# A change to a kernel

A Trainium2 kernel in Tile. Each change is traced through the code before it is run; then its result is given, and at the end why.

## The inputs

From the reference program:

~~~python
kernel_name = 'mk_seq_postln_d2_jaxref_r8_99eb1a'
~~~

The reference program's inputs, by name, type and shape:

~~~text
L0_attn_x: float32 [2, 1024, 128]
L0_attn_Wq: float32 [512, 128]
L0_attn_Wk: float32 [512, 128]
L0_attn_Wv: float32 [1024, 128]
L0_attn_Wg: float32 [1024, 128]
L0_attn_Wo: float32 [128, 1024]
L0_attn_gn_weight: float32 [1024]
L0_attn_gn_bias: float32 [1024]
L0_ffn_norm1_w: float32 [128]
L0_ffn_norm2_w: float32 [128]
L0_ffn_Wq: float32 [128, 128]
L0_ffn_Wdkv: float32 [64, 128]
L0_ffn_Wuk: float32 [128, 64]
L0_ffn_Wuv: float32 [128, 64]
L0_ffn_Wo: float32 [128, 128]
L0_ffn_ln_g: float32 [64]
L0_ffn_ln_b: float32 [64]
L0_ffn_gate_w: float32 [4, 128]
L0_ffn_gate_b: float32 [4]
L0_ffn_W1: float32 [4, 512, 128]
L0_ffn_b1: float32 [4, 512]
L0_ffn_W2: float32 [4, 128, 512]
L0_ffn_b2: float32 [4, 128]
L1_attn_Wq: float32 [128, 128]
L1_attn_bq: float32 [128]
L1_attn_Wk: float32 [128, 128]
L1_attn_bk: float32 [128]
L1_attn_Wv: float32 [128, 128]
L1_attn_bv: float32 [128]
L1_attn_Wo: float32 [128, 128]
L1_ffn_weight: float32 [128, 128]
~~~

## The kernel

This version passes the check below. Parts that the changes do not touch are left out, as marked.

~~~python
from contextlib import ExitStack
import concourse.bass as bass
import concourse.tile as tile
from concourse import mybir
from concourse.masks import make_causal_mask, make_identity
from concourse._compat import with_exitstack
F32 = mybir.dt.float32
AF = mybir.ActivationFunctionType
ALU = mybir.AluOpType
AX = mybir.AxisListType
PSUM = bass.MemoryType.PSUM
P = 128
B, T = 2, 1024
BT = 512
NB = T // BT
NC = BT // P
RH, RD, RV = 8, 64, 128
NG, GH, HD = 4, 4, 8
HW = 32
ONE, NEG0, NEG1 = 8, 9, 10
NE, FF = 4, 512
NF = FF // P
NEG = -1.0e9
NH = NG * GH
VW = HD + 1
VN = (NH - 1) * VW + HW
AHEAD = 11
def _columns(*parts):
    at, out = 0, {}
    for name, n in parts:
        out[name] = (at, n)
        at += n
    return out, at
R_CONST, R_CONST_N = _columns(
    ("cs", 2 * T), ("decay", RH * P), ("gq", RH // 2 * P), ("gk", RH), ("gc", RH // 2)
)
R_W, R_W_N = _columns(
    ("wq", 512), ("wqs", 512), ("wk", 512), ("wks", 512), ("wg", 1024), ("wv", 1024), ("wo", 1024)
)
COLS, COLS_N = _columns(
    ("gn_w", RH), ("gn_b", RH), ("norm1", 1), ("norm2", 1), ("ln_g", 1), ("ln_b", 1),
    ("b1", NE * NF), ("bq", NG), ("bk", NG),
    ("one", 1), ("q_first", 1), ("q_last", 1), ("k_first", 1), ("k_last", 1),
)
M_W, M_W_N = _columns(
    ("wq", 512), ("wqs", 512), ("wdkv", 64), ("wo", 128), ("gate", NE), ("w1", NE * FF), ("w2", NE * FF)
)
M_K, M_K_N = _columns(("wuk", 512), ("wuks", 512), ("wuv", 128))
L_W, L_W_N = _columns(("wq", 512), ("wk", 512), ("wv", 128), ("wo", 128), ("wt", 128))
ROWS, ROWS_N = _columns(("b2", NE * P), ("gate_b", NE), ("bv", P))
@with_exitstack
def block_kernel(
    ctx: ExitStack,
    tc: tile.TileContext,
    x: bass.AP,
    r_const: bass.AP,
    r_w: bass.AP,
    cols: bass.AP,
    m_const: bass.AP,
    m_w: bass.AP,
    m_k: bass.AP,
    l_w: bass.AP,
    rows: bass.AP,
    out: bass.AP,
):
    nc = tc.nc
# ... lines 67 to 80 stand in the diff
    make_identity(nc, ident)
    causal = const.tile([P, BT], F32, name="causal")
    nc.gpsimd.memset(causal, 0.0)
    make_causal_mask(nc, causal[:, BT - P :], mask_val=-1.0e30)
    nhalf = const.tile([P, 16], F32, name="nhalf")
    nc.gpsimd.memset(nhalf, -0.5)
    ones = const.tile([P, P], F32, name="ones")
    nc.gpsimd.memset(ones, 1.0)
    rank = const.tile([P, NE], F32, name="rank")
    for e in range(NE):
        nc.gpsimd.memset(rank[:, e : e + 1], float(NE - e))
    def dims(j):
        return slice(j * HW, j * HW + HD)
    def dense_rows(j):
        return slice(j * HD * NG, (j + 1) * HD * NG)
    cols_sb = const.tile([P, COLS_N], F32, name="cols_sb")
    nc.scalar.dma_start(out=cols_sb, in_=cols)
    def col(name, i=0, rows_=P):
        at, _ = COLS[name]
        return cols_sb[:rows_, at + i : at + i + 1]
    def rstd(var, n, eps, mult=1.0):
        r = small.tile([P, n], F32, tag=f"rstd{n}", name="rstd")
        nc.gpsimd.tensor_scalar(r, var, mult, eps, ALU.mult, ALU.add)
        nc.gpsimd.tensor_tensor(r, r, nhalf[:, :n], ALU.pow)
        return r
    def moments(parts):
        n = len(parts)
        st = small.tile([P, n, 6], F32, tag=f"st{n}", name="st")
        mv = small.tile([P, n, 2], F32, tag=f"mv{n}", name="mv")
        for i, part in enumerate(parts):
# ... lines 111 to 123 stand in the diff
        rpo = rc.enter_context(tc.tile_pool(name="rpo", bufs=2, space=PSUM))
        racc = rc.enter_context(tc.tile_pool(name="racc", bufs=1, space=PSUM))
        rconst = rc.enter_context(tc.tile_pool(name="rconst", bufs=1))
        two = rc.enter_context(tc.tile_pool(name="r2", bufs=2))
        x_sb = {}
        def load_x(m):
            t = two.tile([P, NC, P], F32, tag="x", name=f"x_{m}", bufs=3)
            nc.sync.dma_start(
                out=t, in_=x[m * BT : (m + 1) * BT, :].rearrange("(c p) d -> p c d", p=P)
            )
            x_sb[m] = t
        load_x(0)
        rw = {}
        for i, (name, (at, n)) in enumerate(R_W.items()):
            rw[name] = rconst.tile([P, n], F32, name=f"r_{name}")
            (nc.sync, nc.scalar)[i % 2].dma_start(out=rw[name], in_=r_w[:, at : at + n])
            if i == 1:
                cs = rconst.tile([P, 2, T], F32, name="r_cs")
                at, n = R_CONST["cs"]
                cs_in = r_const[:, at : at + n].rearrange("p (a t) -> p a t", a=2)
                nc.gpsimd.dma_start(out=cs[:, :, :P], in_=cs_in[:, :, :P])
                at = n
                rest = rconst.tile([P, R_CONST_N - n], F32, name="r_rest")
                nc.gpsimd.dma_start(out=rest, in_=r_const[:, at:])
                nc.gpsimd.dma_start(out=cs[:, :, P:], in_=cs_in[:, :, P:])
# ... lines 149 to 155 stand in the diff
        for j in range(GH):
            nc.sync.dma_start(
                out=mcs[dense_rows(j), :],
                in_=m_const[dims(j), :].unsqueeze(1).to_broadcast([HD, NG, 2 * T]),
            )
        mw = load(m_w, {n: M_W[n] for n in M_W if n not in ("w1", "w2")}, P, nc.sync, "m")
        mk = load(m_k, M_K, 64, nc.sync, "mk")
        lw = load(l_w, L_W, P, nc.sync, "l")
        bias = {}
        for name in ("bq", "bk"):
            at, _ = COLS[name]
            bias[name] = const.tile([P, 1], F32, name=f"dense_{name}")
            for j in range(GH):
                nc.sync.dma_start(out=bias[name][dense_rows(j), :], in_=cols[dims(j), at : at + NG])
        rowb = const.tile([P, ROWS_N], F32, name="rowb")
        nc.gpsimd.dma_start(out=rowb, in_=rows.partition_broadcast(P))
        def row(name):
            at, n = ROWS[name]
            return rowb[:, at : at + n]
        def dense_weights():
            for got, names, prefix in (
                (mw, ("wq", "wqs"), "m"), (mk, ("wuk", "wuks"), "m"), (lw, ("wq", "wk"), "l")
            ):
                for name in names:
                    full = got[name].rearrange("p (g j w) -> p j w g", j=GH, w=HW)
                    dense = const.tile([full.shape[0], P], F32, name=f"{prefix}_dense_{name}")
                    nc.gpsimd.tensor_copy(
                        dense.rearrange("p (j d g) -> p j d g", j=GH, d=HD), full[:, :, :HD, :]
                    )
                    got[name] = dense
        def const_of(name):
            at, n = R_CONST[name]
            at -= R_CONST["cs"][1]
            return rest[:, at : at + n]
# ... lines 190 to 193 left out
        wo = rw["wo"].rearrange("p (h f) -> p h f", h=RH)
        wv = rconst.tile([P, RH, RV], F32, name="r_wvc")
# ... lines 196 to 204 left out
        RG = RH // 2
# ... lines 206 to 211 left out
        xT, qT, kT, qd, sg, v, res, mv, pout, state, on = ({} for _ in range(11))
        def transpose_x(n):
# ... lines 214 to 216 left out
            tp = rbank("xT_ps")
# ... lines 218 to 220 left out
        def rotary(n, w, ws, dst, tag):
            pr = rwide("pr")
# ... lines 223 to 225 left out
            at = n % per_seq * P
            tt = two.tile([P, 2, RG, P], F32, tag="rope", name="rope")
# ... lines 228 to 230 left out
            dst[n] = two.tile([P, RG, P], F32, tag=tag, name=tag)
# ... lines 232 to 235 left out
        def gate(n):
            pg = rwide("pg")
# ... lines 238 to 241 left out
        def values(n):
            pv = rwide("pv")
# ... lines 244 to 252 left out
        def scores(n):
            psc = rwide("psc")
            for g in range(RG):
                for a in range(2):
                    rws = slice(a * RD, (a + 1) * RD)
# ... lines 258 to 264 left out
            if not opens(n):
                for g in range(RG):
                    for a in range(2):
                        rws = slice(a * RD, (a + 1) * RD)
# ... lines 269 to 308 left out
        def group_norm(n):
            sq = two.tile([P, 2, RG, P], F32, tag="sq", name="sq")
# ... lines 311 to 337 left out
        def output(n, og):
            py = rbank("py")
# ... lines 340 to 343 left out
            if c == 0:
                res[m] = two.tile([P, NC, P], F32, tag="res", name="res")
                mv[m] = small.tile([P, NC, 2], F32, tag="mv4", name="mv4")
# ... lines 347 to 358 left out
        with tc.manual_schedule():
# ... lines 360 to 364 left out
            gate(0)
# ... lines 366 to 368 left out
            for n in range(n_chunks + 1):
# ... lines 370 to 383 left out
                if nxt:
                    rotary(n + 1, "wq", "wqs", qT, "qT")
                if before:
                    affine(n - 1, pt, og, range(4, RH))
                    nc.vector.tensor_tensor(og, og, sg[n - 1], ALU.mult)
                if n + 2 < n_chunks:
                    transpose_x(n + 2)
                if nxt:
                    rotary(n + 1, "wk", "wks", kT, "kT")
                    decayed_q(n + 1)
                    gate(n + 1)
                if now:
                    normal(n, r)
                if block:
                    layer_norm(*block)
                    block = None
                if before:
                    block = output(n - 1, og)
                if nxt:
                    values(n + 1)
# ... lines 404 to 662 stand in the diff
            pg[:, : NC * NE].rearrange("p (c e) -> p c e", e=NE),
            row("gate_b").unsqueeze(1).to_broadcast([P, NC, NE]),
            ALU.add,
# ... lines 666 to 799 stand in the diff
    inv = (f4(1.0) / np.power(f4(10000.0), np.arange(half, dtype=f4) / f4(half))).astype(f4)
    ang = np.arange(n_pos, dtype=f4)[:, None] * inv[None, :]
    return np.cos(ang, dtype=f4), np.sin(ang, dtype=f4)
def _constants():
    import numpy as np
    f4 = np.float32
    c, s = _rotary(T, RD // 2)
    cs = np.zeros((2, RD // 32, 2, 32, T), f4)
    cs[0] = c.T
    cs[1, :, 0] = -s.T
# ... lines 810 to 814 left out
    scale = RD**-0.5
    decay = np.where(rel >= 0, gamma[:, None, None] ** np.maximum(rel, 0), 0.0) * scale
    decay = decay.reshape(RH // 2, 2, P, P).transpose(2, 1, 0, 3)
    gq = gamma[:, None] ** (n + 1.0) * scale
# ... lines 819 to 823 left out
    c, s = _rotary(T, HD // 2)
    m = np.zeros((2, GH, HW, T), f4)
    m[0, :, : HD // 2] = m[0, :, HD // 2 : HD] = c.T
    m[1, :, : HD // 2] = -s.T
    m[1, :, HD // 2 : HD] = s.T
    m_const = m.reshape(2, P, T).transpose(1, 0, 2).reshape(P, 2 * T)
    marks = np.zeros((GH, HW, 5), f4)
    marks[:, ONE, 0] = 1.0
    marks[:, NEG0, 1] = 1.0
    marks[:, NEG1, 2] = 1.0
    marks[:, NEG1, 3] = NEG * HD**0.5
    marks[:, NEG0, 4] = NEG * HD**0.5
    return r_const, m_const, marks.reshape(P, 5)
def _laid_out(i):
# ... lines 838 to 847 left out
        for name, (at, w) in pack.items():
# ... lines 849 to 860 left out
    m_w = joined(M_W, M_W_N, {
# ... lines 862 to 889 left out
def kernel(**inputs):
# ... lines 891 to 896 left out
    for name, a in laid.items():
        arrays[f"in_{name}"] = np.ascontiguousarray(a)
        args.append(nc.dram_tensor(f"in_{name}", a.shape, F32, kind="ExternalInput").ap())
    args.append(nc.dram_tensor("out_0", (B * T, P), F32, kind="ExternalOutput").ap())
# ... lines 901 to 904 left out
~~~

## The check

Each version is built for the chip and then run in the instruction-level simulator with its race detector on. The run must end, and the outputs must be finite and agree with the reference within bounds. A version can fail by a data race, a semaphore race, a deadlock, NaN or inf, wrong values, a read of memory that it has not written, or a refusal by the build. The simulator fills memory that was never written with NaN and refuses most reads of bytes that still belong to an earlier tile. Tile gives a tile its slot at its first write; tiles of one tag take their slots in the order in which the code first writes them, while other ready work may be reordered; a deadlock over slots is found when the kernel is built. The race detector takes semaphore waits and drains, with what follows from them, as order. Queue order serves between TensorE's matmuls and transposes, except in the row-tile case below; on another engine it does not order a compute instruction's write after an earlier compute instruction's read, whatever the distance. It also counts as data races, when nothing orders them, two engines on one PSUM bank and 32-partition quadrant, reads included; two matmuls from different row tiles of one tiling mode into one bank and quadrant; and two Pool instructions in which different Q7 cores both read or both write the same 16 partitions, the cores being counted from each operand's start partition. A wait on an engine's compute instruction covers its earlier compute instructions. Most reads of SBUF or PSUM bytes last written under another tensor's name are refused, padding included.

## Change 1, to the kernel above

~~~diff
--- before.py
+++ after.py
@@ -67,14 +67,6 @@
     const = ctx.enter_context(tc.tile_pool(name="const", bufs=1))
     keep = ctx.enter_context(tc.tile_pool(name="keep", bufs=1))
     small = ctx.enter_context(tc.tile_pool(name="small", bufs=4))
-    pools = {}
-    def open_banks(stack):
-        pools["ps"] = stack.enter_context(tc.tile_pool(name="ps", bufs=3, space=PSUM))
-        pools["po"] = stack.enter_context(tc.tile_pool(name="po", bufs=2, space=PSUM))
-    def wide(name):
-        return pools["ps"].tile([P, 2, BT], F32, tag="wide", name=name)
-    def bank(name):
-        return pools["po"].tile([P, BT], F32, tag="bank", name=name)
     def mm(o, lhsT, rhs, start=True, stop=True):
         nc.tensor.matmul(o, lhsT, rhs, start=start, stop=stop)
     ident = const.tile([P, P], F32, name="ident")
@@ -111,13 +103,6 @@
             nc.vector.bn_stats(st[:, i, :], part)
             nc.vector.bn_aggr(mv[:, i, :], st[:, i, :])
         return mv
-    def normalize(outs, parts, eps):
-        mv = moments(parts)
-        r = rstd(mv[:, :, 1], len(parts), eps)
-        for i, (o, part) in enumerate(zip(outs, parts)):
-            nc.vector.tensor_scalar(
-                o, part, mv[:, i, 0:1], r[:, i : i + 1], ALU.subtract, ALU.mult
-            )
     x1 = [[keep.tile([P, NC, P], F32, name=f"x1_{b}_{k}") for k in range(NB)] for b in range(B)]
     with ExitStack() as rc:
         rps = rc.enter_context(tc.tile_pool(name="rps", bufs=2, space=PSUM))
@@ -149,7 +134,8 @@
         def load(src, pack, n_rows, engine, prefix):
             got = {}
             for name, (at, n) in pack.items():
-                got[name] = const.tile([n_rows, n], F32, name=f"{prefix}_{name}")
+                pool = rconst if n == NH * HW else const
+                got[name] = pool.tile([n_rows, n], F32, name=f"{prefix}_{name}")
                 engine.dma_start(out=got[name], in_=src[:, at : at + n])
             return got
         mcs = const.tile([P, 2 * T], F32, name="mcs")
@@ -404,259 +390,151 @@
                 if n == 1:
                     dense_weights()
             layer_norm(*block)
+    x2 = x1
     late = ctx.enter_context(tc.tile_pool(name="late", bufs=1))
     for i, name in enumerate(("w1", "w2")):
         at, n = M_W[name]
         mw[name] = late.tile([P, n], F32, name=f"m_{name}")
-        (nc.sync, nc.scalar)[i].dma_start(out=mw[name], in_=m_w[:, at : at + n])
+    def load_experts():
+        for name in ("w1", "w2"):
+            at, n = M_W[name]
+            nc.sync.dma_start(out=mw[name], in_=m_w[:, at : at + n])
     v_aug = [late.tile([P, T // P, VN], F32, name=f"v_aug_{b}") for b in range(B)]
     def v_heads(b):
         return v_aug[b][:, :, : NH * VW].rearrange("p t (h w) -> p t h w", w=VW)
-    for b in range(B):
-        nc.gpsimd.memset(v_aug[b], 0.0)
-        nc.gpsimd.memset(v_heads(b)[:, :, :, HD : HD + 1], 1.0)
-    zeros = late.tile([P, T], F32, name="zeros")
-    nc.gpsimd.memset(zeros, 0.0)
-    m_pad = [late.tile([P, NC, GH, HW], F32, name=f"m_pad_{i}") for i in range(2)]
-    for t in m_pad:
-        nc.gpsimd.memset(t, 0.0)
+    qT = [late.tile([P, NG, T], F32, name=f"qT_{b}") for b in range(B)]
+    kT = [late.tile([P, NG, T], F32, name=f"kT_{b}") for b in range(B)]
+    m_pad = late.tile([P, NC, GH, HW], F32, name="m_pad")
     o_tok = [[late.tile([P, NC, P], F32, name=f"o_tok_{b}_{k}") for k in range(NB)] for b in range(B)]
-    x2 = [[late.tile([P, NC, P], F32, name=f"x2_{b}_{k}") for k in range(NB)] for b in range(B)]
+    w3 = late.tile([P, P], F32, name="w3")
+    sc3 = late.tile([P, 3], F32, name="sc3")
+    ring = ctx.enter_context(tc.tile_pool(name="ring", bufs=1, space=PSUM))
+    work = ctx.enter_context(tc.tile_pool(name="work", bufs=2))
+    jobs_sb = ctx.enter_context(tc.tile_pool(name="jobs", bufs=1))
+    turn = [0]
+    def slot(name):
+        turn[0] += 1
+        return ring.tile([P, BT], F32, tag=f"b{turn[0] % 8}", name=name)
+    def hrows(j):
+        return slice(j * HW, (j + 1) * HW)
+    def block_of(k):
+        return slice(k * BT, (k + 1) * BT)
+    def flat(t):
+        return t.rearrange("p c d -> p (c d)")
     def transposed(src, name):
-        tp = bank(name)
+        tp = slot(name)
         for c in range(NC):
             nc.tensor.transpose(tp[:, c * P : (c + 1) * P], src[:, c, :], ident)
         return tp
-    def rmsnorm_T(work, src, weight):
-        sq = work.tile([P, NC, P], F32, tag="tmp", name="sq")
+    def by_tile(src, w, name):
+        py = slot(name)
+        n = w.shape[1]
+        for c in range(NC):
+            mm(py[:, c * n : (c + 1) * n], src[:, c * P : (c + 1) * P], w)
+        return py
+    def stats(parts):
+        mv = moments(parts)
+        return mv, rstd(mv[:, :, 1], len(parts), 1e-5)
+    def apply(outs, parts, mv, r):
+        for i, (o, part) in enumerate(zip(outs, parts)):
+            nc.vector.tensor_scalar(
+                o, part, mv[:, i, 0:1], r[:, i : i + 1], ALU.subtract, ALU.mult
+            )
+    def tiles(t):
+        return [t[:, c, :] for c in range(NC)]
+    def scratch(tag, name, shape=(P, NC, P)):
+        return jobs_sb.tile(list(shape), F32, tag=tag, name=name)
+    def rmsnorm_T(src, weight, got, lane=""):
+        sq = scratch(lane + "sq", "sq")
         nc.gpsimd.tensor_tensor(sq, src, src, ALU.mult)
+        yield 1
         ss = small.tile([P, NC], F32, tag="ss", name="ss")
         nc.vector.tensor_reduce(ss, sq, AX.X, ALU.add)
         r = rstd(ss, NC, 1e-6, 1.0 / P)
-        xn = work.tile([P, NC, P], F32, tag="xn", name="xn")
+        xn = scratch(lane + "xn", "xn")
         nc.gpsimd.tensor_tensor(xn, src, r.unsqueeze(2).to_broadcast([P, NC, P]), ALU.mult)
+        yield 2
         tp = transposed(xn, "xn_ps")
-        xnT = work.tile([P, BT], F32, tag="xnT", name="xnT")
-        nc.vector.tensor_scalar(xnT, tp, weight, None, ALU.mult)
-        return xnT
-    def attention(qT, kT, masked, scale):
-        stack = ExitStack()
-        ring = stack.enter_context(tc.tile_pool(name="ring", bufs=1, space=PSUM))
-        work = stack.enter_context(tc.tile_pool(name="awork", bufs=2))
-        esp = stack.enter_context(tc.tile_pool(name="es", bufs=3))
-        turn = [0]
-        def slot(name):
-            turn[0] += 1
-            return ring.tile([P, BT], F32, tag=f"b{turn[0] % 8}", name=name)
-        def hrows(j):
-            return slice(j * HW, (j + 1) * HW)
-        steps = [(b, k, g) for b in range(B) for k in range(NB) for g in range(NG)]
-        s_items, t_items = [], []
-        for i, (b, k, g) in enumerate(steps):
-            if masked:
-                s_items += [(i, c, half, BT) for half in range(k) for c in range(NC)]
-                s_items += [(i, c, k, (c + 1) * P) for c in reversed(range(NC))]
-                t_items += [(i, kt, max(0, kt * P - k * BT)) for kt in range((k + 1) * NC)]
-            else:
-                s_items += [(i, c, half, BT) for half in range(NB) for c in range(NC)]
-                t_items += [(i, kt, 0) for kt in range(T // P)]
-        s_last = {it[0]: n for n, it in enumerate(s_items)}
-        t_last = {it[0]: n for n, it in enumerate(t_items)}
-        parts, es, sums = {}, {}, {}
-        def score(item, heads):
-            i, c, half, n = item
-            b, k, g = steps[i]
-            q, kk = qT[b][:, g, :], kT[b][:, g, :]
-            tok = slice(k * BT + c * P, k * BT + (c + 1) * P)
-            if i not in parts:
-                parts[i] = small.tile([P, NC, GH, NB], F32, tag="parts", name="parts")
-            got = []
-            for j in heads:
-                sc = slot("sc")
-                rws = hrows(j)
-                mm(sc[:, :n], q[rws, tok], kk[rws, half * BT : half * BT + n])
-                got.append((j, sc))
-            return got
-        def maxima(item, got):
-            i, c, half, n = item
-            k = steps[i][1]
-            for j, sc in got:
-                part = parts[i][:, c, j, half : half + 1]
-                if masked and half == k:
-                    spare = work.tile([P, BT], F32, tag="spare", name="spare")
-                    nc.vector.tensor_tensor_reduce(
-                        out=spare[:, :n], in0=sc[:, :n], in1=causal[:, BT - n :], scale=1.0,
-                        scalar=-3.0e38, op0=ALU.add, op1=ALU.max, accum_out=part,
-                    )
+        got["xnT"] = scratch(lane + "xnT", "xnT", (P, BT))
+        nc.scalar.activation(got["xnT"], tp, AF.Identity, scale=weight)
+        yield 1
+    def padding(b):
+        if b == 0:
+            nc.gpsimd.memset(m_pad, 0.0)
+        nc.gpsimd.memset(v_aug[b], 0.0)
+        nc.gpsimd.memset(v_heads(b)[:, :, :, HD : HD + 1], 1.0)
+        for g in range(NG):
+            nc.gpsimd.memset(qT[b][:, g, :], 0.0)
+            nc.scalar.activation(
+                kT[b][:, g, :], mcs[:, :T], AF.Identity, bias=col("one"), scale=0.0
+            )
+            yield 0
+        for at, name in ((0, "q_first"), (T - 1, "q_last")):
+            t = qT[b][:, :, at]
+            nc.gpsimd.tensor_tensor(t, t, col(name).to_broadcast([P, NG]), ALU.add)
+        yield 1
+    def spread(dst, k, dense):
+        for j in range(GH):
+            nc.sync.dma_start(out=dst[dims(j), :, block_of(k)], in_=dense[dense_rows(j), :])
+    def mla_inputs(b, k, alone=False):
+        got = {}
+        yield from rmsnorm_T(x1[b][k], col("norm1"), got)
+        xnT = got["xnT"]
+        def rotary_dense(dst, w, ws, src, tag):
+            tt = scratch("mrope", "mrope", (P, 2, BT))
+            table = mcs.rearrange("p (a t) -> p a t", a=2)[:, :, block_of(k)]
+            for i, name in enumerate((w, ws)):
+                pr = slot("mpr")
+                mm(pr, name, src)
+                if alone:
+                    nc.vector.tensor_tensor(tt[:, i, :], pr, table[:, i, :], ALU.mult)
                 else:
-                    nc.vector.tensor_reduce(part, sc[:, :n], AX.X, ALU.max)
-        def shifts(i):
-            k = steps[i][1]
-            n_half = k + 1 if masked else NB
-            nc.vector.tensor_reduce(
-                m_pad[i % 2][:, :, :, ONE], parts[i][:, :, :, :n_half], AX.X, ALU.max, negate=True
-            )
-        def enter(i):
-            b, k, g = steps[i]
-            tp = slot("m_ps")
-            src = m_pad[i % 2].rearrange("p c j w -> p c (j w)")
-            for c in range(NC):
-                nc.tensor.transpose(tp[:, c * P : (c + 1) * P], src[:, c, :], ident)
-            blk = qT[b][:, g, k * BT : (k + 1) * BT]
-            nc.vector.tensor_tensor(blk, tp, blk, ALU.add)
-        def shifted(n_item, heads):
-            i, kt, lo = t_items[n_item]
-            b, k, g = steps[i]
-            q, kk = qT[b][:, g, :], kT[b][:, g, :]
-            n = BT - lo
-            if n_item not in es:
-                es[n_item] = esp.tile([P, GH, BT], F32, tag="es", name="es")
-            got = []
-            for j in heads:
-                sct = slot("sct")
-                rws = hrows(j)
-                mm(sct[:, :n], kk[rws, kt * P : (kt + 1) * P], q[rws, k * BT + lo : (k + 1) * BT])
-                got.append((j, sct))
-            return got
-        def exps(n_item, got):
-            i, kt, lo = t_items[n_item]
-            n = BT - lo
-            for j, sct in got:
-                nc.scalar.activation(es[n_item][:, j, :n], sct[:, :n], AF.Exp, scale=scale)
-        def bar(n_item):
-            i, kt, lo = t_items[n_item]
-            if masked and kt * P >= steps[i][1] * BT:
-                d = es[n_item][:, :, :P]
-                nc.gpsimd.affine_select(
-                    out=d, in_=d, pattern=[[0, GH], [1, P]], compare_op=ALU.is_ge, fill=0.0,
-                    base=0, channel_multiplier=-1,
-                )
-        def product(n_item):
-            i, kt, lo = t_items[n_item]
-            b, k, g = steps[i]
-            acc = slot("acc")
-            for j in range(GH):
-                at = (g * GH + j) * VW
-                mm(acc[hrows(j), lo:], v_aug[b][:, kt, at : at + HW], es[n_item][:, j, : BT - lo])
-            if kt == 0:
-                sums[i] = work.tile([P, BT], F32, tag="oT", name="oT")
-                nc.scalar.copy(sums[i], acc)
-            else:
-                part = work.tile([P, BT], F32, tag="part", name="part")
-                nc.scalar.copy(part[:, lo:], acc[:, lo:])
-                nc.gpsimd.tensor_tensor(sums[i][:, lo:], sums[i][:, lo:], part[:, lo:], ALU.add)
-        def finish(i):
-            b, k, g = steps[i]
-            tp = slot("o_ps")
-            for c in range(NC):
-                nc.tensor.transpose(tp[:, c * P : (c + 1) * P], sums[i][:, c * P : (c + 1) * P], ident)
-            tp = tp.rearrange("p (h w) -> p h w", w=HW)
-            rec = small.tile([P, NC * GH], F32, tag="rec", name="rec")
-            nc.vector.reciprocal(rec, tp[:, :, ONE])
-            nc.vector.tensor_tensor(
-                o_tok[b][k][:, :, g * GH * HD : (g + 1) * GH * HD].rearrange(
-                    "p c (j d) -> p c j d", d=HD
-                ),
-                tp[:, :, :HD].rearrange("p (c j) d -> p c j d", c=NC),
-                rec.rearrange("p (c j) -> p c j", c=NC).unsqueeze(3).to_broadcast([P, NC, GH, HD]),
-                ALU.mult,
-            )
-        n_items = len(s_items)
-        with tc.manual_schedule():
-            for tick in range(n_items + AHEAD + 4):
-                si = tick if tick < n_items else None
-                ti = tick - AHEAD if 0 <= tick - AHEAD < n_items else None
-                for s_heads, t_heads in (((0, 1), (2, 3)), ((2, 3), (0, 1))):
-                    got_s = score(s_items[si], s_heads) if si is not None else ()
-                    got_t = shifted(ti, t_heads) if ti is not None else ()
-                    if si is not None:
-                        maxima(s_items[si], got_s)
-                    if ti is not None:
-                        exps(ti, got_t)
-                if ti is not None:
-                    bar(ti)
-                if si is not None and s_last[s_items[si][0]] == si:
-                    shifts(s_items[si][0])
-                ai = tick - AHEAD - 1
-                if 0 <= ai < n_items:
-                    product(ai)
-                si = tick - 1
-                if 0 <= si < n_items and s_last[s_items[si][0]] == si:
-                    enter(s_items[si][0])
-                ai = tick - AHEAD - 3
-                if 0 <= ai < n_items and t_last[t_items[ai][0]] == ai:
-                    finish(t_items[ai][0])
-        stack.close()
-    def project(work, src, w, name):
+                    nc.scalar.copy(tt[:, i, :], pr)
+            if not alone:
+                nc.gpsimd.tensor_tensor(tt, tt, table, ALU.mult)
+            dense = scratch(tag, "dense", (P, BT))
+            engine = nc.vector if alone else nc.gpsimd
+            engine.tensor_tensor(dense, tt[:, 0, :], tt[:, 1, :], ALU.add)
+            spread(dst, k, dense)
+        pl = by_tile(xnT, mw["wdkv"], "pl")
+        plat = scratch("plat", "plat", (P, NC, 64))
+        nc.scalar.copy(flat(plat), pl[:, : NC * 64])
+        yield 1
+        mv, r = stats(tiles(plat))
+        rotary_dense(qT[b], mw["wq"], mw["wqs"], xnT, "sq")
+        yield 2
+        apply(tiles(plat), tiles(plat), mv, r)
+        yield 1
+        tp = slot("lat_ps")
+        for c in range(NC):
+            nc.tensor.transpose(tp[:64, c * P : (c + 1) * P], plat[:, c, :], ident)
+        latT = scratch("joT", "latT", (64, BT))
+        nc.scalar.activation(
+            latT, tp[:64, :], AF.Identity, bias=col("ln_b", 0, 64), scale=col("ln_g", 0, 64)
+        )
+        yield 1
+        pv = by_tile(latT, mk["wuv"], "mpv")
+        nc.scalar.copy(
+            v_heads(b)[:, k * NC : (k + 1) * NC, :, :HD],
+            pv.rearrange("p (c h d) -> p c h d", c=NC, d=HD),
+        )
+        rotary_dense(kT[b], mk["wuk"], mk["wuks"], latT, "xn")
+        yield 1
+    def project(src, w, name, got, tag):
         tp = transposed(src, f"{name}T_ps")
-        oT = work.tile([P, BT], F32, tag="oT", name=f"{name}T")
-        nc.vector.tensor_copy(oT, tp)
-        py = bank(f"{name}_ps")
-        for c in range(NC):
-            mm(py[:, c * P : (c + 1) * P], oT[:, c * P : (c + 1) * P], w)
-        return py
-    def flat(t):
-        return t.rearrange("p c d -> p (c d)")
-    def padding(qT, kT, barred):
-        for g in range(NG):
-            q, k = qT[:, g, :], kT[:, g, :]
-            nc.gpsimd.memset(q, 0.0)
-            nc.scalar.activation(k, zeros, AF.Identity, bias=col("one"))
-            if barred:
-                for t, at, name in (
-                    (q, 0, "q_first"), (q, T - 1, "q_last"), (k, 0, "k_first"), (k, T - 1, "k_last"),
-                ):
-                    nc.gpsimd.tensor_tensor(t[:, at : at + 1], t[:, at : at + 1], col(name), ALU.add)
-    def spread(dst, blk, dense):
-        for j in range(GH):
-            nc.sync.dma_start(out=dst[dims(j), :, blk], in_=dense[dense_rows(j), :])
-    def mla_inputs(work, b, qT, kT):
-        for k in range(NB):
-            blk = slice(k * BT, (k + 1) * BT)
-            xnT = rmsnorm_T(work, x1[b][k], col("norm1"))
-            if k == 0:
-                padding(qT, kT, False)
-            pl = bank("pl")
-            for c in range(NC):
-                mm(pl[:, c * 64 : (c + 1) * 64], xnT[:, c * P : (c + 1) * P], mw["wdkv"])
-            lat = work.tile([P, NC, 64], F32, tag="lat", name="lat")
-            normalize(
-                [lat[:, c, :] for c in range(NC)],
-                [pl[:, c * 64 : (c + 1) * 64] for c in range(NC)],
-                1e-5,
-            )
-            tp = bank("lat_ps")
-            for c in range(NC):
-                nc.tensor.transpose(tp[:64, c * P : (c + 1) * P], lat[:, c, :], ident)
-            latT = work.tile([64, BT], F32, tag="latT", name="latT")
-            nc.vector.tensor_scalar(
-                latT, tp[:64, :], col("ln_g", 0, 64), col("ln_b", 0, 64), ALU.mult, ALU.add
-            )
-            pv = bank("mpv")
-            for c in range(NC):
-                mm(pv[:, c * P : (c + 1) * P], latT[:, c * P : (c + 1) * P], mk["wuv"])
-            nc.scalar.copy(
-                v_heads(b)[:, k * NC : (k + 1) * NC, :, :HD],
-                pv.rearrange("p (c h d) -> p c h d", c=NC, d=HD),
-            )
-            for dst, w, ws, src in (
-                (qT, mw["wq"], mw["wqs"], xnT), (kT, mk["wuk"], mk["wuks"], latT)
-            ):
-                pr = wide("mpr")
-                mm(pr[:, 0, :], w, src)
-                mm(pr[:, 1, :], ws, src)
-                tt = work.tile([P, 2, BT], F32, tag="mrope", name="mrope")
-                nc.vector.tensor_tensor(
-                    tt, pr, mcs.rearrange("p (a t) -> p a t", a=2)[:, :, blk], ALU.mult
-                )
-                dense = work.tile([P, BT], F32, tag="dense", name="dense", bufs=4)
-                nc.vector.tensor_tensor(dense, tt[:, 0, :], tt[:, 1, :], ALU.add)
-                spread(dst, blk, dense)
-    def experts(work, b, k, xa):
-        xnT = rmsnorm_T(work, xa, col("norm2"))
-        pg = bank("pgate")
-        for c in range(NC):
-            mm(pg[:, c * NE : (c + 1) * NE], xnT[:, c * P : (c + 1) * P], mw["gate"])
+        oT = scratch(tag, f"{name}T", (P, BT))
+        nc.scalar.copy(oT, tp)
+        yield 1
+        got["py"] = by_tile(oT, w, f"{name}_ps")
+    def experts(b, k):
+        got = {}
+        yield from project(o_tok[b][k], mw["wo"], "mo", got, "e_xn")
+        xa = scratch("e_xa", "xa")
+        nc.vector.tensor_tensor(flat(xa), got["py"], flat(x1[b][k]), ALU.add)
+        yield 1
+        yield from rmsnorm_T(xa, col("norm2"), got, "e_")
+        xnT = got["xnT"]
+        pg = by_tile(xnT, mw["gate"], "pgate")
         lg = small.tile([P, NC, NE], F32, tag="lg", name="lg")
         nc.vector.tensor_tensor(
             lg,
@@ -666,134 +544,319 @@
         )
         top = small.tile([P, NC], F32, tag="top", name="top")
         oh = small.tile([P, NC, NE], F32, tag="oh", name="oh")
-        top_b = top.unsqueeze(2).to_broadcast([P, NC, NE])
         nc.vector.tensor_reduce(top, lg, AX.X, ALU.max)
-        nc.vector.tensor_tensor(oh, lg, top_b, ALU.is_equal)
+        nc.vector.tensor_tensor(oh, lg, top.unsqueeze(2).to_broadcast([P, NC, NE]), ALU.is_equal)
         nc.vector.tensor_tensor(oh, oh, rank.unsqueeze(1).to_broadcast([P, NC, NE]), ALU.mult)
         top2 = small.tile([P, NC], F32, tag="top2", name="top2")
         nc.vector.tensor_reduce(top2, oh, AX.X, ALU.max)
         nc.vector.tensor_tensor(oh, oh, top2.unsqueeze(2).to_broadcast([P, NC, NE]), ALU.is_equal)
-        acc = work.tile([P, NC, P], F32, tag="res", name="moe_acc")
+        acc = scratch("e_acc", "moe_acc")
         nc.gpsimd.tensor_tensor(acc, x1[b][k], xa, ALU.add)
+        yield 1
+        def first(e, f, hT):
+            ph = slot("ph")
+            at = e * FF + f * P
+            mm(ph, mw["w1"][:, at : at + P], xnT)
+            bias = col("b1", e * NF + f)
+            if f % 2:
+                nc.vector.tensor_scalar(hT[:, f, :], ph, bias, 0.0, ALU.add, ALU.max)
+            else:
+                nc.scalar.activation(hT[:, f, :], ph, AF.Relu, bias=bias)
+        def second(e, c, hT):
+            py = slot("pmoe")
+            for f in range(NF):
+                at = (e * NF + f) * P
+                mm(
+                    py[:, :P], hT[:, f, c * P : (c + 1) * P], mw["w2"][:, at : at + P],
+                    start=f == 0, stop=f == NF - 1,
+                )
+            nc.vector.scalar_tensor_tensor(
+                acc[:, c, :], py[:, :P], oh[:, c, e : e + 1], acc[:, c, :], ALU.mult, ALU.add
+            )
+        def bias_2(e):
+            yb = scratch("e_sq", "yb")
+            nc.gpsimd.tensor_tensor(
+                yb, row("b2")[:, e * P : (e + 1) * P].unsqueeze(1).to_broadcast([P, NC, P]),
+                oh[:, :, e : e + 1].to_broadcast([P, NC, P]), ALU.mult,
+            )
+            nc.gpsimd.tensor_tensor(acc, acc, yb, ALU.add)
         for e in range(NE):
-            hT = work.tile([P, NF, BT], F32, tag="hT", name="hT")
-            for f in range(0, NF, 2):
-                ph = wide("ph")
-                for i in range(2):
-                    at = e * FF + (f + i) * P
-                    mm(ph[:, i, :], mw["w1"][:, at : at + P], xnT)
-                bias = [col("b1", e * NF + f + i) for i in range(2)]
-                nc.scalar.activation(hT[:, f, :], ph[:, 0, :], AF.Relu, bias=bias[0])
-                nc.vector.tensor_scalar(hT[:, f + 1, :], ph[:, 1, :], bias[1], 0.0, ALU.add, ALU.max)
-            py = bank("pmoe")
-            for c in range(NC):
-                for f in range(NF):
-                    at = (e * NF + f) * P
-                    mm(
-                        py[:, c * P : (c + 1) * P], hT[:, f, c * P : (c + 1) * P],
-                        mw["w2"][:, at : at + P], start=f == 0, stop=f == NF - 1,
-                    )
-            ye = work.tile([P, NC, P], F32, tag="tmp", name="ye")
-            nc.vector.tensor_tensor(
-                ye,
-                py.rearrange("p (c d) -> p c d", c=NC),
-                row("b2")[:, e * P : (e + 1) * P].unsqueeze(1).to_broadcast([P, NC, P]),
-                ALU.add,
-            )
-            nc.gpsimd.tensor_tensor(ye, ye, oh[:, :, e : e + 1].to_broadcast([P, NC, P]), ALU.mult)
-            nc.gpsimd.tensor_tensor(acc, acc, ye, ALU.add)
-        normalize(
-            [x2[b][k][:, c, :] for c in range(NC)], [acc[:, c, :] for c in range(NC)], 1e-5
-        )
-    def heads_tiles(pool, name):
-        return [pool.tile([P, NG, T], F32, name=f"{name}_{b}") for b in range(B)]
-    with ExitStack() as mc:
-        qk = mc.enter_context(tc.tile_pool(name="mqk", bufs=1))
-        qT, kT = heads_tiles(qk, "mqT"), heads_tiles(qk, "mkT")
-        with ExitStack() as ic:
-            open_banks(ic)
-            work = ic.enter_context(tc.tile_pool(name="mwork", bufs=2))
-            for b in range(B):
-                mla_inputs(work, b, qT[b], kT[b])
-        attention(qT, kT, True, HD**-0.5)
-    with ExitStack() as ec:
-        open_banks(ec)
-        work = ec.enter_context(tc.tile_pool(name="ework", bufs=2))
-        for b in range(B):
-            for k in range(NB):
-                py = project(work, o_tok[b][k], mw["wo"], "mo")
-                xa = work.tile([P, NC, P], F32, tag="xa", name="xa")
-                nc.vector.tensor_tensor(flat(xa), py, flat(x1[b][k]), ALU.add)
-                experts(work, b, k, xa)
-    w3 = late.tile([P, P], F32, name="w3")
-    below = late.tile([P, P], F32, name="below")
-    sc3 = late.tile([P, 3], F32, name="sc3")
+            hT = scratch("e_hT", "hT", (P, NF, BT))
+            for i in range(0, NF, 2):
+                first(e, i, hT)
+                first(e, i + 1, hT)
+                bias_2(e) if i else None
+                yield 1
+            for i in range(0, NC, 2):
+                second(e, i, hT)
+                second(e, i + 1, hT)
+                yield 1
+        mv, r = stats(tiles(acc))
+        yield 1
+        apply(tiles(x2[b][k]), tiles(acc), mv, r)
+        yield 1
     def ternary():
         wt = lw["wt"]
         rs = small.tile([P, 1], F32, tag="rs", name="rs")
         nc.vector.tensor_reduce(rs, wt, AX.X, ALU.add, apply_absolute_value=True)
-        pw = bank("pw")
+        yield 1
+        pw = slot("pw")
         mm(pw[:, :1], ones, rs)
         nc.vector.tensor_scalar(sc3[:, 0:1], pw[:, :1], 1.0 / (P * P), 1e-5, ALU.mult, ALU.max)
         nc.vector.tensor_scalar(sc3[:, 1:2], sc3[:, 0:1], 0.5, None, ALU.mult)
         nc.vector.tensor_scalar(sc3[:, 2:3], sc3[:, 0:1], -0.5, None, ALU.mult)
         nc.vector.tensor_scalar(w3, wt, sc3[:, 1:2], sc3[:, 0:1], ALU.is_gt, ALU.mult)
+        below = jobs_sb.tile([P, P], F32, tag="xn", name="below")
         nc.vector.tensor_scalar(below, wt, sc3[:, 2:3], sc3[:, 0:1], ALU.is_lt, ALU.mult)
         nc.vector.tensor_tensor(w3, w3, below, ALU.subtract)
-    def attn_inputs(work, b, qT, kT):
+        yield 1
+    def attn_inputs(b, k):
+        at, name = ((0, "k_first"), (T - 1, "k_last"))[k]
+        t = kT[b][:, :, at]
+        nc.gpsimd.tensor_tensor(t, t, col(name).to_broadcast([P, NG]), ALU.add)
+        if k == 0:
+            for g in range(NG):
+                nc.sync.dma_start(
+                    out=qT[b][ONE::HW, g, :],
+                    in_=causal[:GH, :P].unsqueeze(1).to_broadcast([GH, T // P, P]),
+                )
+        tp = transposed(x2[b][k], "x2_ps")
+        x2T = scratch("joT", "x2T", (P, BT))
+        nc.scalar.copy(x2T, tp)
+        yield 1
+        pv = by_tile(x2T, lw["wv"], "lpv")
+        for c in range(NC):
+            nc.vector.tensor_tensor(
+                v_heads(b)[:, k * NC + c, :, :HD],
+                pv[:, c * P : (c + 1) * P].rearrange("p (h d) -> p h d", d=HD),
+                row("bv").rearrange("p (h d) -> p h d", d=HD),
+                ALU.add,
+            )
+        for dst, w, name, tag in (
+            (qT[b], lw["wq"], "bq", "sq"), (kT[b], lw["wk"], "bk", "xn")
+        ):
+            pr = slot("lpr")
+            mm(pr, w, x2T)
+            dense = scratch(tag, "dense", (P, BT))
+            nc.scalar.activation(dense, pr, AF.Identity, bias=bias[name])
+            spread(dst, k, dense)
+        yield 1
+    def outputs(b, k):
+        got = {}
+        yield from project(o_tok[b][k], lw["wo"], "lo", got, "joT")
+        r3 = scratch("sq", "r3")
+        nc.vector.tensor_tensor(flat(r3), got["py"], flat(x2[b][k]), ALU.add)
+        mv, r = stats(tiles(r3))
+        yield 1
+        x3 = scratch("mrope", "x3")
+        apply(tiles(x3), tiles(r3), mv, r)
+        yield 1
+        yield from project(x3, w3, "lf", got, "joT")
+        r4 = scratch("xn", "r4")
+        nc.vector.tensor_tensor(flat(r4), got["py"], flat(x3), ALU.add)
+        mv, r = stats(tiles(r4))
+        yield 1
+        ob = scratch("xnT", "ob")
+        apply(tiles(ob), tiles(r4), mv, r)
+        at = b * T + k * BT
+        nc.sync.dma_start(out=out[at : at + BT, :].rearrange("(c p) d -> p c d", p=P), in_=ob)
+        yield 1
+    scale = HD**-0.5
+    steps = [
+        (a, b, k, g) for a in range(2) for b in range(B) for k in range(NB) for g in range(NG)
+    ]
+    s_items, t_items = [], []
+    for i, (a, b, k, g) in enumerate(steps):
+        if a == 0:
+            s_items += [(i, c, half, BT) for half in range(k) for c in range(NC)]
+            s_items += [(i, c, k, (c + 1) * P) for c in reversed(range(NC))]
+            t_items += [(i, kt, max(0, kt * P - k * BT)) for kt in range((k + 1) * NC)]
+        else:
+            s_items += [(i, c, half, BT) for half in range(NB) for c in range(NC)]
+            t_items += [(i, kt, 0) for kt in range(T // P)]
+    s_last = {it[0]: n for n, it in enumerate(s_items)}
+    t_last = {it[0]: n for n, it in enumerate(t_items)}
+    parts, es, sums = {}, {}, {}
+    def score(item, heads):
+        i, c, half, n = item
+        a, b, k, g = steps[i]
+        tok = slice(k * BT + c * P, k * BT + (c + 1) * P)
+        if i not in parts:
+            parts[i] = small.tile([P, NC, GH, NB], F32, tag="parts", name="parts")
+        got = []
+        for j in heads:
+            sc = slot("sc")
+            rws = hrows(j)
+            mm(sc[:, :n], qT[b][rws, g, tok], kT[b][rws, g, half * BT : half * BT + n])
+            got.append((j, sc))
+        return got
+    def maxima(item, got):
+        i, c, half, n = item
+        a, b, k, g = steps[i]
+        for j, sc in got:
+            part = parts[i][:, c, j, half : half + 1]
+            if a == 0 and half == k:
+                spare = work.tile([P, BT], F32, tag="spare", name="spare", bufs=1)
+                nc.vector.tensor_tensor_reduce(
+                    out=spare[:, :n], in0=sc[:, :n], in1=causal[:, BT - n :], scale=1.0,
+                    scalar=-3.0e38, op0=ALU.add, op1=ALU.max, accum_out=part,
+                )
+            else:
+                nc.vector.tensor_reduce(part, sc[:, :n], AX.X, ALU.max)
+    def shifts(i):
+        a, b, k, g = steps[i]
+        n_half = NB if a else k + 1
+        nc.vector.tensor_reduce(
+            m_pad[:, :, :, ONE], parts[i][:, :, :, :n_half], AX.X, ALU.max, negate=True
+        )
+    def enter(i):
+        a, b, k, g = steps[i]
+        tp = transposed(m_pad.rearrange("p c j w -> p c (j w)"), "m_ps")
+        blk = qT[b][:, g, block_of(k)]
+        nc.vector.tensor_tensor(blk, tp, blk, ALU.add)
+    def shifted(n_item, heads):
+        i, kt, lo = t_items[n_item]
+        a, b, k, g = steps[i]
+        n = BT - lo
+        if n_item not in es:
+            es[n_item] = work.tile([P, GH, BT], F32, tag="es", name="es")
+        got = []
+        for j in heads:
+            sct = slot("sct")
+            rws = hrows(j)
+            mm(
+                sct[:, :n], kT[b][rws, g, kt * P : (kt + 1) * P],
+                qT[b][rws, g, k * BT + lo : (k + 1) * BT],
+            )
+            got.append((j, sct))
+        return got
+    def exps(n_item, got):
+        i, kt, lo = t_items[n_item]
+        n = BT - lo
+        for j, sct in got:
+            nc.scalar.activation(es[n_item][:, j, :n], sct[:, :n], AF.Exp, scale=scale)
+    def bar(n_item):
+        i, kt, lo = t_items[n_item]
+        a, b, k, g = steps[i]
+        if a == 0 and kt * P >= k * BT:
+            d = es[n_item][:, :, :P]
+            nc.gpsimd.affine_select(
+                out=d, in_=d, pattern=[[0, GH], [1, P]], compare_op=ALU.is_ge, fill=0.0,
+                base=0, channel_multiplier=-1,
+            )
+    def product(n_item):
+        i, kt, lo = t_items[n_item]
+        a, b, k, g = steps[i]
+        acc = slot("acc")
+        for j in range(GH):
+            at = (g * GH + j) * VW
+            mm(acc[hrows(j), lo:], v_aug[b][:, kt, at : at + HW], es[n_item][:, j, : BT - lo])
+        if kt == 0:
+            sums[i] = work.tile([P, BT], F32, tag="oT", name="oT")
+            nc.scalar.copy(sums[i], acc)
+        else:
+            part = work.tile([P, BT], F32, tag="part", name="part", bufs=1)
+            nc.scalar.copy(part[:, lo:], acc[:, lo:])
+            nc.gpsimd.tensor_tensor(sums[i][:, lo:], sums[i][:, lo:], part[:, lo:], ALU.add)
+    def finish(i):
+        a, b, k, g = steps[i]
+        tp = transposed(sums[i].rearrange("p (c t) -> p c t", c=NC), "o_ps")
+        tp = tp.rearrange("p (h w) -> p h w", w=HW)
+        rec = small.tile([P, NC * GH], F32, tag="rec", name="rec")
+        nc.vector.reciprocal(rec, tp[:, :, ONE])
+        nc.vector.tensor_tensor(
+            o_tok[b][k][:, :, g * GH * HD : (g + 1) * GH * HD].rearrange(
+                "p c (j d) -> p c j d", d=HD
+            ),
+            tp[:, :, :HD].rearrange("p (c j) d -> p c j d", c=NC),
+            rec.rearrange("p (c j) -> p c j", c=NC).unsqueeze(3).to_broadcast([P, NC, GH, HD]),
+            ALU.mult,
+        )
+    n_items = len(s_items)
+    s_first = {}
+    for n, it in enumerate(s_items):
+        s_first.setdefault(it[0], n)
+    def step_of(a, b, k, g):
+        return ((a * B + b) * NB + k) * NG + g
+    def ends(a, b, k):
+        return t_last[step_of(a, b, k, NG - 1)] + AHEAD + 4
+    def starts(a, b, k):
+        return s_first[step_of(a, b, k, 0)]
+    def setup():
+        load_experts()
+        yield from ternary()
+    class Job:
+        def __init__(self, at, by, stages, after=()):
+            self.at, self.by, self.stages, self.after, self.done = at, by, stages, after, False
+        def step(self, tick):
+            try:
+                self.at = max(self.at, tick) + next(self.stages)
+            except StopIteration:
+                self.done = True
+    light = [
+        Job(0, starts(0, 0, 1), mla_inputs(0, 1)),
+        Job(0, starts(0, 1, 0), padding(1)),
+        Job(0, ends(0, 0, 0), setup()),
+        Job(0, starts(0, 1, 0), mla_inputs(1, 0)),
+        Job(0, starts(0, 1, 1), mla_inputs(1, 1)),
+    ]
+    heavy = []
+    for b in range(B):
+        made = [Job(ends(0, b, k), starts(1, b, 0) - 3, experts(b, k)) for k in range(NB)]
+        heavy += made
         for k in range(NB):
-            blk = slice(k * BT, (k + 1) * BT)
-            tp = transposed(x2[b][k], "x2_ps")
-            x2T = work.tile([P, BT], F32, tag="xnT", name="x2T")
-            nc.vector.tensor_copy(x2T, tp)
-            if k == 0:
-                padding(qT, kT, True)
-            pv = bank("lpv")
-            for c in range(NC):
-                mm(pv[:, c * P : (c + 1) * P], x2T[:, c * P : (c + 1) * P], lw["wv"])
-            for c in range(NC):
-                nc.vector.tensor_tensor(
-                    v_heads(b)[:, k * NC + c, :, :HD],
-                    pv[:, c * P : (c + 1) * P].rearrange("p (h d) -> p h d", d=HD),
-                    row("bv").rearrange("p (h d) -> p h d", d=HD),
-                    ALU.add,
-                )
-            pr = wide("lpr")
-            mm(pr[:, 0, :], lw["wq"], x2T)
-            mm(pr[:, 1, :], lw["wk"], x2T)
-            for i, (dst, name) in enumerate(((qT, "bq"), (kT, "bk"))):
-                dense = work.tile([P, BT], F32, tag="dense", name="dense", bufs=4)
-                nc.scalar.activation(dense, pr[:, i, :], AF.Identity, bias=bias[name])
-                spread(dst, blk, dense)
-    with ExitStack() as ac:
-        qk = ac.enter_context(tc.tile_pool(name="lqk", bufs=1))
-        qT, kT = heads_tiles(qk, "lqT"), heads_tiles(qk, "lkT")
-        with ExitStack() as ic:
-            open_banks(ic)
-            work = ic.enter_context(tc.tile_pool(name="lwork", bufs=2))
-            ternary()
-            for b in range(B):
-                attn_inputs(work, b, qT[b], kT[b])
-        attention(qT, kT, False, HD**-0.5)
-    with ExitStack() as oc:
-        open_banks(oc)
-        work = oc.enter_context(tc.tile_pool(name="owork", bufs=2))
-        for b in range(B):
-            for k in range(NB):
-                py = project(work, o_tok[b][k], lw["wo"], "lo")
-                r3 = work.tile([P, NC, P], F32, tag="r3", name="r3")
-                nc.vector.tensor_tensor(flat(r3), py, flat(x2[b][k]), ALU.add)
-                x3 = work.tile([P, NC, P], F32, tag="x3", name="x3")
-                normalize([x3[:, c, :] for c in range(NC)], [r3[:, c, :] for c in range(NC)], 1e-5)
-                py = project(work, x3, w3, "lf")
-                r4 = work.tile([P, NC, P], F32, tag="r4", name="r4")
-                nc.vector.tensor_tensor(flat(r4), py, flat(x3), ALU.add)
-                ob = work.tile([P, NC, P], F32, tag="ob", name="ob")
-                normalize([ob[:, c, :] for c in range(NC)], [r4[:, c, :] for c in range(NC)], 1e-5)
-                at = b * T + k * BT
-                nc.sync.dma_start(
-                    out=out[at : at + BT, :].rearrange("(c p) d -> p c d", p=P), in_=ob
-                )
+            light.append(
+                Job(ends(0, b, NB - 1), starts(1, b, 0), attn_inputs(b, k), made[k : k + 1])
+            )
+    last_tick = n_items + AHEAD + 4
+    light += [Job(ends(1, b, k), last_tick, outputs(b, k)) for b in range(B) for k in range(NB)]
+    lanes = [heavy, light]
+    def side_work(tick):
+        for lane in lanes:
+            stepped = False
+            while lane:
+                job = lane[0]
+                due = any(j.by <= tick for j in lane)
+                ready = job.at <= tick and not stepped and all(j.done for j in job.after)
+                if not due and not ready:
+                    break
+                job.step(tick)
+                stepped = job.at > tick
+                if job.done:
+                    lane.pop(0)
+    with tc.manual_schedule():
+        first_in, first_pad = mla_inputs(0, 0, True), padding(0)
+        next(first_in)
+        next(first_in)
+        for _ in first_pad:
+            pass
+        for _ in first_in:
+            pass
+        for tick in range(last_tick):
+            si = tick if tick < n_items else None
+            ti = tick - AHEAD if 0 <= tick - AHEAD < n_items else None
+            side_work(tick)
+            for s_heads, t_heads in (((0, 1), (2, 3)), ((2, 3), (0, 1))):
+                got_s = score(s_items[si], s_heads) if si is not None else ()
+                got_t = shifted(ti, t_heads) if ti is not None else ()
+                if si is not None:
+                    maxima(s_items[si], got_s)
+                if ti is not None:
+                    exps(ti, got_t)
+            if ti is not None:
+                bar(ti)
+            if si is not None and s_last[s_items[si][0]] == si:
+                shifts(s_items[si][0])
+            ai = tick - AHEAD - 1
+            if 0 <= ai < n_items:
+                product(ai)
+            si = tick - 1
+            if 0 <= si < n_items and s_last[s_items[si][0]] == si:
+                enter(s_items[si][0])
+            ai = tick - AHEAD - 3
+            if 0 <= ai < n_items and t_last[t_items[ai][0]] == ai:
+                finish(t_items[ai][0])
+        side_work(last_tick)
 def _rotary(n_pos, half):
     import numpy as np
     f4 = np.float32
~~~

### Trace

1. Hunks in order.
 - The pools `ps`/`po` with `wide`/`bank`, and `normalize`, are removed.
 - `load` puts 512-wide weights in `rconst` instead of `const`.
 - `x2 = x1`. `w1`/`w2` are loaded by `load_experts` on sync. `qT`, `kT` become two tiles each in `late`, shared by both attentions. There is one `m_pad`, and `zeros` is gone.
 - PSUM becomes one pool `ring` with tags b0..b7, one bank each, for everything after `rc`. `work` has es 2, oT 2, spare 1, part 1. `jobs` has bufs=1.
 - Projections, experts and outputs become generators, run as `Job`s in two lanes inside one `manual_schedule`.

2. Weights in `rconst`: does anything read them after `rc` closes? The 512-wide ones are wq, wqs, wuk, wuks, and the l pack's wq, wk. `dense_weights` copies exactly those six into `const` and replaces `got[name]`; it is called at `if n == 1: dense_weights()`, inside `rc`. Later reads of `mw["wq"]` therefore name the dense tile.

3. Space after `rc`.
 - const is about 20 KiB (mcs 8, dense 3, rowb 2.5, causal 2, rest small); keep 8; small about 3.
 - late: 16 (w1, w2) + 10.4 (v_aug) + 64 (q, k) + 2 + 8 + 0.5, about 101 KiB.
 - work: 16 + 2 + 4 + 2 = 24. jobs: 13 for the light tags, 18 for the e_ tags.
 - The sum is near 190 KiB against about 208 usable. PSUM is exactly 8 banks.

4. Item counts. In a=0, k=0 gives 4 score and 4 t items per group, and k=1 gives 8 and 8; a=1 gives 8 and 8. So s indices are: a0 b0 0..47, a0 b1 48..95, a1 b0 96..159, a1 b1 160..223. With AHEAD 11, `enter(i)` comes at n_first+8 at the latest, before the first `shifted` at n_first+11. The next `shifts` is at least 4 ticks after the previous one and `enter` is 1 tick after its own, so one `m_pad` is enough.

5. Do two `es` buffers deadlock? At tick t, `exps(ti)` allocates and then `product(ti-1)` runs. At t+1, item ti-1 has been read, so its slot is free. Two are live at most. `sums`: step i+1 allocates one tick after the last product of i, `finish(i)` runs one tick after that, and step i+2 allocates at least 4 ticks after step i+1. Two slots hold. `part` and `spare` are consumed within their own item.

6. Can a ring slot be held over 8 later allocations? Each producer is followed by its reader before a `yield`: `transposed` then the activation, `by_tile` then the copy. `got["py"]` is set as `project` ends, and `yield from` returns straight to the add. In the tick body at most four (sc, sct pairs) are open together. Closed by those lines.

7. Do row-tiled matmuls share a bank? Each head takes its own slot. Reusing a bank follows the reader of its previous tile, which itself waited for the earlier matmul. `product` writes four column quadrants of one bank with full-height operands. The Trainium skill's PSUM page limits only different row tiles, and allows different column tiles in one bank. `second` accumulates one group at a time, in columns :P of its own slot.

8. Jobs, light lane: `mla_inputs(0,1)` runs over ticks 0–10 (needed by 16), padding(1) at 10, setup 11–13, mla(1,0) and mla(1,1) to about 33 (needed by 48 and 64). Heavy lane: experts(0,0) from 30, at about 24 ticks each. Heavy is stepped first; is `w1` written before tick 30? Setup starts at 11, so yes. (0,1) starts at 62, and (1,0), (1,1) follow back to back until about 134, before the limits 93 and 157.

9. Lane tags: light uses sq, xn, xnT, mrope, plat, joT; heavy uses e_*. Within a lane a job finishes before the next begins. Each reused tag follows its last reader: q's dense takes "sq" after the reduce; k's dense takes "xn" after the transpose; x3 in "mrope" is read by r4 before another job allocates it. `mv4` and `rstd4` have four slots and at most one holder per lane across a yield; the outputs start only after all experts, since `attn_inputs(1,1)` stands in front of them.

10. Reused q/k rows. After a=0, q row ONE holds the negative maxima. Is it cleared? `qT[b][ONE::HW, g, :]` covers rows 8, 40, 72, 104, filled from `causal[:GH, :P]`. The mask sits only in columns 384 up, so these are zeros. Element counts are 4×1024 and 4×8×128; the kernel's bias load already pairs [32,1] with [8,4]. The partition step stands in dim 0, where the skill's DMA page says the DGE takes partitions from. It is issued at tick 62 or later for b=0, while the last product of a0 b0 is at tick 59. For b=1 it is 110 against 107.

11. NEG rows: `q_first` and `q_last` are now present in a=0. k's NEG0/NEG1 rows are zero then, since `activation(..., bias=col("one"), scale=0.0)` writes only row ONE. The contribution is 0. `mcs` is written on all 128 rows by four 32-row loads, so 0·x is finite. k_first and k_last are added in `attn_inputs`, and `spread` touches only rows 0–7 of each quadrant, so they survive. `enter` adds zeros elsewhere.

12. `x2 = x1`: experts reads x1 for `xa` and `acc`, then `apply` overwrites it. `mla_inputs` has finished long before. `outputs` reads x2 afterwards. o_tok is read by experts before the a=1 `finish` writes it, since the heavy limit precedes starts(1,b,0).

13. Experts arithmetic: acc + py·oh in `scalar_tensor_tensor` plus b2·oh in `bias_2`, called once per expert (i=2), equals the old (py+b2)·oh. There is one PSUM input per VectorE instruction, and Pool operands are all SBUF from partition 0.

14. Tail: the last `finish` is at 223+14=237; outputs(1,1) are ready at 238 and due at 239, and `side_work(239)` drains both lanes. Every output row is stored.

15. Left-out `rc` lines could still name `normalize` or `bank`; they are not shown, and the printed calls use `rbank`/`rwide`.

16. Weighing: no fault was found. The riskiest new access is the strided clearing DMA of q row ONE, ordered by Tile's tracking and placed by `ends(0, b, NB - 1)`. The forecast is that the version passes.

Verdict before the run: it passes the check (chance of passing: 77 in 100).

### Result

The version passed the check. It also gave the right result on a Trainium2 chip.

## Why change 1 passed

A near version produced NaN or inf:

~~~text
NonfiniteError: dt.float32@sct_7315_set:[[512, 128], [1, 512]]_acted has 223 nonfinite elements, 0.34027099609375%
~~~

From that version to this one:

~~~diff
--- before.py
+++ after.py
@@ -460,4 +460,6 @@
         yield 1
     def padding(b):
+        if b == 0:
+            nc.gpsimd.memset(m_pad, 0.0)
         nc.gpsimd.memset(v_aug[b], 0.0)
         nc.gpsimd.memset(v_heads(b)[:, :, :, HD : HD + 1], 1.0)
~~~

The easiest place to break was `m_pad`. `shifts` writes only `m_pad[:, :, :, ONE]`, one column in 32. `enter` then transposes the whole tile and adds it to `qT[b][:, g, block_of(k)]`. The other 31 columns must therefore hold zeros before the first `enter` at tick 4.

The diff removes the old `for t in m_pad:` memset. Its replacement is `if b == 0:` with `nc.gpsimd.memset(m_pad, 0.0)` in `padding`, and `for _ in first_pad:` runs it before the tick loop. Nothing else ever writes those columns, so one fill serves all 32 steps.

The near version lacks exactly these two lines, and its message names an `sct` tile after an activation: 223 of 65536 elements are nonfinite. Columns 0–7 of each head change q's real dimensions. In the first attention the others meet zero rows of `kT`, where a NaN would still spread.

Only 223 bad elements fit leftover finite values whose `exp` overflows better than memory full of NaN. That mechanism is likely: the message does not show what `m_pad` held, and stated checker rules would suggest NaN or a refused read. The rule, that a tile read whole, with all its values used, must be written whole first, comes from the code; the check refuses most reads that break it, but the near version's message names a later activation.

The trace in hindsight. No step named the deciding line. Step 11 says "`enter` adds zeros elsewhere" without quoting the memset that makes it true, and step 4 finds one `m_pad` enough from timing alone; the conclusions are true, the main risk was left unproved.

Two counts are false. Step 8, "until about 134": the yields of each `experts` job add up to 1+1+4+1+16+2 = 25 ticks, so the jobs run 62, 87, 112 to 137, still before 157. Step 10, "For b=1 it is 110": `attn_inputs(1, 0)` also waits for `experts(1, 0)`, done at 112. Step 11's "writes only row ONE" is also wrong in its wording: the activation writes every row of `kT[b][:, g, :]`, with 1 at row ONE and 0 elsewhere, and that full write is what makes the NEG0/NEG1 rows zero.

The pass settles the strided clearing DMA, the space estimate and step 15's doubt over left-out lines.

To carry over. When a change moves the initial fill of a tile that is later written in one column but read whole, find the new fill and show that it runs before the first whole read.
